# A change to a kernel

A Trainium2 kernel in Tile for eight cores. Each change is traced through the code before it is run; then its result is given, and at the end why.

## The reference

~~~python
import numpy as np
import jax
import jax.numpy as jnp
def _softmax(x, axis=-1):
    return jax.nn.softmax(x, axis=axis)
def _gelu(x):
    return jax.nn.gelu(x, approximate=True)
def _silu(x):
    return jax.nn.silu(x)
def _sigmoid(x):
    return jax.nn.sigmoid(x)
def _layernorm(x, axis=-1, eps=1e-05):
    m = jnp.mean(x, axis=axis, keepdims=True)
    v = jnp.var(x, axis=axis, keepdims=True)
    return (x - m) / jnp.sqrt(v + eps)
def _scatter_add(tgt, idx, src, axis=0):
    return tgt.at[idx].add(src)
def _segment_sum(src, seg, n):
    return jax.ops.segment_sum(src, seg, n)
kernel_name = 'mk_adj_seq_d2_adj_r2_e6bbbb'
def setup_float32(seed: int=0):
    np.random.seed(seed)
    _w = jnp.asarray
    def _rec_inputs():
        import jax
        import jax.numpy as jnp
        _gk = jax.random.key(0)
        x = -0.0005207 + 1.001 * jax.random.normal(jax.random.fold_in(_gk, 1), (128, 64, 128), jnp.float32)
        _a = jax.random.bernoulli(jax.random.fold_in(_gk, 2), 0.0625, (128, 64, 64))
        _a = jnp.logical_or(_a, jnp.swapaxes(_a, -1, -2))
        _a = jnp.logical_or(_a, jnp.eye(64, dtype=bool))
        _af = _a.astype(jnp.float32)
        _af = _af * jax.random.uniform(jax.random.fold_in(_gk, 3), (128, 64, 64), jnp.float32, 0.05, 0.000488281)
        adj = _af
        return (x, adj)
    x, adj = _rec_inputs()
    def _L0_gnn_setup():
        import jax, jax.numpy as jnp
        import numpy as np
        EPS = 0.001
        key = jax.random.key(0)
        k1, k2, k3, k4 = jax.random.split(key, 4)
        B, N, F = (8, 1024, 128)
        x = jax.random.normal(k1, (B, N, F), dtype=jnp.float32)
        a = jax.random.uniform(k2, (B, N, N), dtype=jnp.float32) / N
        W = jax.random.normal(k3, (F, F), dtype=jnp.float32) * (1.0 / np.sqrt(F))
        b = jnp.zeros((F,), dtype=jnp.float32)
        gamma = jnp.ones((F,), dtype=jnp.float32)
        beta = jnp.zeros((F,), dtype=jnp.float32)
        return {'x': x, 'a': a, 'W': W, 'b': b, 'gamma': gamma, 'beta': beta}
    _L0_gnn_all = _L0_gnn_setup()
    _L0_gnn_in = {k: v for k, v in _L0_gnn_all.items() if k in ('W', 'b', 'gamma', 'beta')}
    del _L0_gnn_all
    def _L1_gnn_setup():
        import jax, jax.numpy as jnp
        import numpy as np
        B, N, D, H = (32, 64, 128, 128)
        LN_EPS = 1e-05
        def _mlp(x, W1, b1, g, beta, W2, b2):
            h = x @ W1 + b1
            mu = jnp.mean(h, axis=-1, keepdims=True)
            var = jnp.var(h, axis=-1, keepdims=True)
            h = (h - mu) * jax.lax.rsqrt(var + LN_EPS) * g + beta
            h = jax.nn.gelu(h, approximate=False)
            return h @ W2 + b2
        key = jax.random.key(0)
        ks = jax.random.split(key, 10)
        s = lambda fan_in: 1.0 / np.sqrt(fan_in)
        return {'slots': jax.random.normal(ks[0], (B, N, D), dtype=jnp.float32), 'adjacency': jax.random.uniform(ks[1], (B, N, N), dtype=jnp.float32), 'We1': jax.random.uniform(ks[2], (2 * D, H), minval=-s(2 * D), maxval=s(2 * D), dtype=jnp.float32), 'be1': jnp.zeros((H,), jnp.float32), 'ge': jnp.ones((H,), jnp.float32), 'bge': jnp.zeros((H,), jnp.float32), 'We2': jax.random.uniform(ks[3], (H, D), minval=-s(H), maxval=s(H), dtype=jnp.float32), 'be2': jnp.zeros((D,), jnp.float32), 'Wn1': jax.random.uniform(ks[4], (2 * D, H), minval=-s(2 * D), maxval=s(2 * D), dtype=jnp.float32), 'bn1': jnp.zeros((H,), jnp.float32), 'gn': jnp.ones((H,), jnp.float32), 'bgn': jnp.zeros((H,), jnp.float32), 'Wn2': jax.random.uniform(ks[5], (H, D), minval=-s(H), maxval=s(H), dtype=jnp.float32), 'bn2': jnp.zeros((D,), jnp.float32)}
    _L1_gnn_all = _L1_gnn_setup()
    _L1_gnn_in = {k: v for k, v in _L1_gnn_all.items() if k in ('We1', 'be1', 'ge', 'bge', 'We2', 'be2', 'Wn1', 'bn1', 'gn', 'bgn', 'Wn2', 'bn2')}
    del _L1_gnn_all
    return {'x': x, 'adj': adj, 'L0_gnn_W': _L0_gnn_in['W'], 'L0_gnn_b': _L0_gnn_in['b'], 'L0_gnn_gamma': _L0_gnn_in['gamma'], 'L0_gnn_beta': _L0_gnn_in['beta'], 'L1_gnn_We1': _L1_gnn_in['We1'], 'L1_gnn_be1': _L1_gnn_in['be1'], 'L1_gnn_ge': _L1_gnn_in['ge'], 'L1_gnn_bge': _L1_gnn_in['bge'], 'L1_gnn_We2': _L1_gnn_in['We2'], 'L1_gnn_be2': _L1_gnn_in['be2'], 'L1_gnn_Wn1': _L1_gnn_in['Wn1'], 'L1_gnn_bn1': _L1_gnn_in['bn1'], 'L1_gnn_gn': _L1_gnn_in['gn'], 'L1_gnn_bgn': _L1_gnn_in['bgn'], 'L1_gnn_Wn2': _L1_gnn_in['Wn2'], 'L1_gnn_bn2': _L1_gnn_in['bn2']}
def reference_float32(x, adj, L0_gnn_W, L0_gnn_b, L0_gnn_gamma, L0_gnn_beta, L1_gnn_We1, L1_gnn_be1, L1_gnn_ge, L1_gnn_bge, L1_gnn_We2, L1_gnn_be2, L1_gnn_Wn1, L1_gnn_bn1, L1_gnn_gn, L1_gnn_bgn, L1_gnn_Wn2, L1_gnn_bn2):
    import jax
    import jax.numpy as jnp
    def _L0_gnn_ref(x, a, W, b, gamma, beta):
        import jax, jax.numpy as jnp
        import numpy as np
        EPS = 0.001
        h = jnp.einsum('bnm,bmf->bnf', a, x @ W) + b
        mu = jnp.mean(h, axis=1, keepdims=True)
        var = jnp.var(h, axis=1, keepdims=True)
        hn = (h - mu) * jax.lax.rsqrt(var + EPS) * gamma + beta
        s = hn * jax.nn.sigmoid(hn)
        return s + x
    def _L1_gnn_ref(slots, adjacency, We1, be1, ge, bge, We2, be2, Wn1, bn1, gn, bgn, Wn2, bn2):
        import jax, jax.numpy as jnp
        import numpy as np
        B, N, D, H = (32, 64, 128, 128)
        LN_EPS = 1e-05
        def _mlp(x, W1, b1, g, beta, W2, b2):
            h = x @ W1 + b1
            mu = jnp.mean(h, axis=-1, keepdims=True)
            var = jnp.var(h, axis=-1, keepdims=True)
            h = (h - mu) * jax.lax.rsqrt(var + LN_EPS) * g + beta
            h = jax.nn.gelu(h, approximate=False)
            return h @ W2 + b2
        b, n, d = slots.shape
        ei = jnp.broadcast_to(slots[:, :, None, :], (b, n, n, d))
        ej = jnp.broadcast_to(slots[:, None, :, :], (b, n, n, d))
        edge_feat = jnp.concatenate([ei, ej], axis=-1)
        edge_out = _mlp(edge_feat, We1, be1, ge, bge, We2, be2)
        mask = 1.0 - jnp.eye(n, dtype=slots.dtype)
        w = adjacency * mask
        messages = jnp.einsum('bij,bijd->bid', w, edge_out)
        node_input = jnp.concatenate([slots, messages], axis=-1)
        delta = _mlp(node_input, Wn1, bn1, gn, bgn, Wn2, bn2)
        return slots + delta
    x = _L0_gnn_ref(x, adj, L0_gnn_W, L0_gnn_b, L0_gnn_gamma, L0_gnn_beta)
    x = _L1_gnn_ref(x, adj, L1_gnn_We1, L1_gnn_be1, L1_gnn_ge, L1_gnn_bge, L1_gnn_We2, L1_gnn_be2, L1_gnn_Wn1, L1_gnn_bn1, L1_gnn_gn, L1_gnn_bgn, L1_gnn_Wn2, L1_gnn_bn2)
    return x
_drawn_inputs = setup_float32
def setup_float32(seed=0):
    import zlib
    import numpy as np
    out = dict(_drawn_inputs(seed))
    spreads = {'L0_gnn_b': (0.0, 0.8),
     'L0_gnn_gamma': (1.0, 0.2),
     'L0_gnn_beta': (0.0, 0.1),
     'L1_gnn_be1': (0.0, 0.8),
     'L1_gnn_ge': (1.0, 0.6),
     'L1_gnn_bge': (0.0, 0.8),
     'L1_gnn_be2': (0.0, 0.713),
     'L1_gnn_bn1': (0.0, 0.1),
     'L1_gnn_gn': (1.0, 0.2),
     'L1_gnn_bgn': (0.0, 0.27),
     'L1_gnn_bn2': (0.0, 0.1)}
    factors = {}
    for name, (base, spread) in spreads.items():
        noise = np.random.default_rng([zlib.crc32(name.encode()), seed]).standard_normal(out[name].shape)
        drawn = base * np.exp(spread * noise) if base else spread * noise
        out[name] = jnp.asarray(drawn.astype(out[name].dtype))
    for name, factor in factors.items():
        out[name] = (out[name] * factor).astype(out[name].dtype)
    return out
def setup_inputs():
    return {k: jnp.asarray(v).astype(jnp.bfloat16) for k, v in setup_float32(0).items()}
def reference(**inputs):
    out = reference_float32(**{k: v.astype(jnp.float32) for k, v in inputs.items()})
    return jax.tree.map(lambda v: v.astype(jnp.bfloat16), out)
~~~

## The kernel

This version passes the check below. Lines that stand in the diff are not repeated here, as marked.

~~~python
import concourse.tile as tile
import concourse.bass as bass
from concourse import mybir
BF = mybir.dt.bfloat16
F32 = mybir.dt.float32
I32 = mybir.dt.int32
# ... lines 7 to 13 stand in the diff
def kernel(tc, ins, outs):
    nc = tc.nc
    V, P, S_, T_, SY = nc.vector, nc.gpsimd, nc.scalar, nc.tensor, nc.sync
    from contextlib import ExitStack
    with ExitStack() as es:
        cp = es.enter_context(tc.sbuf_pool(name="cp", bufs=1))
        wk = es.enter_context(tc.sbuf_pool(name="wk", bufs=2))
        sm = es.enter_context(tc.sbuf_pool(name="sm", bufs=4))
        pm = es.enter_context(tc.psum_pool(name="pm", bufs=2))
        pa = es.enter_context(tc.psum_pool(name="pa", bufs=1))
        pw = es.enter_context(tc.psum_pool(name="pw", bufs=3))
        AD = cp.tile([128, NP, 2, 64], BF, name="AD")
        x2 = cp.tile([128, NP, 128], BF, name="x2")
        adv = ins["adj"].rearrange("(t g) n m -> (g n) t m", g=2)
        xv = ins["x"].rearrange("(t g) n k -> (g n) t k", g=2)
        def col(nm):
            return ins[nm].rearrange("(p o) -> p o", o=1)
        def row(nm):
            return ins[nm].rearrange("(o p) -> o p", o=1)
        W = cp.tile([128, 128], BF, name="W")
        We1 = cp.tile([128, 2, 128], BF, name="We1")
        cols = cp.tile([128, 8], BF, name="cols")
        cnames = ["L0_gnn_gamma", "L0_gnn_beta", "L1_gnn_be1", "L1_gnn_ge", "L1_gnn_gn", "L1_gnn_bgn", "L1_gnn_be2"]
        be1r = cp.tile([128, 128], BF, name="be1r")
        We2 = cp.tile([128, 128], BF, name="We2")
        Wn1 = cp.tile([128, 2, 128], BF, name="Wn1")
        Wn2 = cp.tile([128, 128], BF, name="Wn2")
        bn2r = cp.tile([128, 128], BF, name="bn2r")
        BN = cp.tile([128, 128], BF, name="BN")
# ... lines 43 to 126 stand in the diff
            ccol(SY, 5)
        x1T = cp.tile([128, NP, 128], BF, name="x1T")
        WS = cp.tile([128, NP, 128], BF, name="WS")
        BR = cp.tile([128, 128], BF, name="BR")
        W21 = cp.tile([128, 128], BF, name="W21")
        be2z = cp.tile([128, 128], BF, name="be2z")
        ones0 = cp.tile([128, 128], BF, name="ones0")
        e1 = cp.tile([128, 1], F32, name="e1")
        def L0(t0, t1):
            n = t1 - t0
            G = 2 * n
            if t0:
                P.tensor_copy(out=AD[:, t0:t1, 1, :], in_=AD[:, t0:t1, 0, :])
                yield
# ... lines 141 to 192 stand in the diff
        def nodeconsts():
            P.memset(be2z[:], 0.0)
            P.tensor_copy(out=be2z[:, 0:1], in_=cols[:, 6:7])
            P.memset(ones0[:], 0.0)
            P.memset(ones0[:, 0:1], 1.0)
            P.tensor_copy(out=e1[:], in_=ident[:, 1:2])
            P.tensor_copy(out=c32[:], in_=cols[:, 4:6])
            wt = pw.tile([128, 128], BF, name="wt", tag="w")
            T_.transpose(wt[:], We2[:], ident[:])
            we2T = cp.tile([128, 128], BF, name="we2T")
            V.tensor_copy(out=we2T[:], in_=wt[:])
            yield
            pp = pw.tile([128, 256], F32, name="pp", tag="w")
            T_.matmul(pp[:, 0:128], lhsT=we2T[:], rhs=Wn1[:, 1], start=True, stop=True)
            T_.matmul(pp[:, 128:256], lhsT=be2z[:], rhs=Wn1[:, 1], start=True, stop=False)
            T_.matmul(pp[:, 128:256], lhsT=ident[:], rhs=BN[:], start=False, stop=True)
            V.tensor_copy(out=W21[:], in_=pp[:, 0:128])
            V.tensor_copy(out=BR[:], in_=pp[:, 128:256])
            yield
        def wsrows(t0, t1):
            n = t1 - t0
            pp = pw.tile([128, 512], F32, name="pws", tag="w")
            T_.matmul(pp[:, 0:128 * n], lhsT=ones0[:], rhs=Wagg[:, t0:t1].rearrange("p t g b u -> p (t g b u)"), start=True, stop=True)
            V.tensor_scalar(out=WS[:, t0:t1].rearrange("p t n -> p (t n)"), in0=pp[:, 0:128 * n], scalar1=e1[:, 0:1], scalar2=None, op0=A.add)
            yield
        def L1a(t, eng):
            MV = MVb[t % NS]
# ... lines 220 to 225 stand in the diff
            eng.tensor_tensor(out=SQ[:], in0=QP[:], in1=QP[:], op=A.mult)
            QPm = wk.tile([128, 288], BF, name="QPm")
            P.memset(QPm[:, 256:288], 0.0)
            qm = QPm[:, 0:256].rearrange("p (g c) -> p g c", g=2)
            P.tensor_copy(out=qm[:, :, 32:96], in_=QP[:, 0:128].rearrange("p (g c) -> p g c", g=2))
            P.tensor_copy(out=bass.AP(qm.tensor, qm.offset, [list(qm.ap[0]), [128, 2], [96, 2], [1, 32]]),
                          in_=QP[:, 128:256].rearrange("p (g v c) -> p g v c", g=2, v=2))
# ... lines 233 to 274 stand in the diff
            D = Dm[t % 2]
            Rt, Rb = RR[t]
# ... lines 277 to 300 stand in the diff
        pts, Gs = {}, {}
        def smm(k):
            t, g, c = k // 8, (k // 4) % 2, k % 4
            pts[k] = pm.tile([128, 8, 128], F32, name="pt")
            for b in range(8):
                T_.matmul(pts[k][:, b], lhsT=Sb[t % NS][:, g, 8 * c + b], rhs=MVb[t % NS][:, 2 * g + c // 2], start=True, stop=True)
        def gelu(k):
            Gs[k] = wk.tile([128, 8, 128], BF, name="G", bufs=3)
            S_.activation(Gs[k][:], pts[k][:], AF.Gelu)
        def agg(k):
            t, g, c = k // 8, (k // 4) % 2, k % 4
            for b in range(8):
                i = 8 * c + b
                T_.matmul(ags[t][:, g * 64 + 2 * i:g * 64 + 2 * i + 2], lhsT=Gs[k][:, b], rhs=Wagg[:, t, g, i], start=True, stop=True)
        def node(t, cc, recv, every):
            aT = wk.tile([128, 128], BF, name="aT")
            V.tensor_copy(out=aT[:], in_=ags[t])
            yield
            H = AG[:, 2]
            T_.matmul(H, lhsT=x1T[:, t], rhs=Wn1[:, 0], start=True, stop=False)
            T_.matmul(H, lhsT=WS[:, t], rhs=BR[:], start=False, stop=False)
            T_.matmul(H, lhsT=aT[:], rhs=W21[:], start=False, stop=True)
            yield
            Hs = wk.tile([128, 128], F32, name="Hs")
            V.tensor_copy(out=Hs[:], in_=H)
            st = sm.tile([128, 6], F32, name="nst")
            V.bn_stats(out=st[:], in_=Hs[:])
            mv = sm.tile([128, 2], F32, name="nmv")
            V.bn_aggr(out=mv[:], in_=st[:])
            rs = sm.tile([128, 1], F32, name="nrs")
            V.tensor_scalar(out=rs[:], in0=mv[:, 1:2], scalar1=1e-5, scalar2=None, op0=A.add)
            P.tensor_tensor(out=rs[:], in0=rs[:], in1=mhalf[:, 0:1], op=A.pow)
            yield
            hn = wk.tile([128, 128], BF, name="nhn")
            V.tensor_scalar(out=hn[:], in0=Hs[:], scalar1=mv[:, 0:1], scalar2=rs[:, 0:1], op0=A.subtract, op1=A.mult)
            yield
            hT = AG[:, 3].bitcast(BF)[:, 0:128]
            T_.transpose(hT, hn[:], ident[:])
            yield
            gT = wk.tile([128, 128], BF, name="ngT")
            S_.activation(gT[:], hT, AF.Gelu, scale=c32[:, 0:1], bias=c32[:, 1:2])
            yield
            O = AG[:, 2]
            T_.matmul(O, lhsT=x1T[:, t], rhs=ident[:], start=True, stop=False)
            T_.matmul(O, lhsT=gT[:], rhs=Wn2[:], start=False, stop=True)
            yield
            V.tensor_tensor(out=mine[:, t], in0=O, in1=bn2r[:], op=A.add)
            cc.remote_dma_broadcast_einops(every[t][:], mine[:, t], remote_sem=recv[t], repeat="R p f -> S p R f")
            cc.wait_inc(recv[t], 16, acquire=[every[t][:]])
            yield
        def store(t):
            SY.dma_start(out=outs[0].rearrange("(r t g) n d -> t (g n) r d", r=8, t=8)[t], in_=every[t][:])
# ... lines 353 to 369 stand in the diff
            def chain(*gs):
# ... lines 371 to 383 stand in the diff
            with tc.manual_schedule():
                smm(0)
                for k in range(8 * NP):
                    t, c = k // 8, k % 8
                    for e in plan[t]:
                        if e[0] == c:
                            live.append(e)
                    if k + 1 < 8 * NP:
                        smm(k + 1)
                    gelu(k)
                    if k:
                        agg(k - 1)
                    nxt = []
                    for e in live:
                        alive = True
                        for _ in range(e[1]):
                            if next(e[2], "end") == "end":
                                alive = False
                                break
                        if alive:
                            nxt.append(e)
                    live = nxt
                agg(8 * NP - 1)
                for e in live:
                    for _ in e[2]:
                        pass
                for _ in nd(NP - 1):
                    pass
                for _ in chain(store(NP - 2), store(NP - 1)):
                    pass
~~~

## The check

Each version is built for the chip and then run in the instruction-level simulator with its race detector on. The run must end, and the outputs must be finite and agree with the reference within bounds. A version can fail by a data race, a semaphore race, a deadlock, NaN or inf, wrong values, a read of memory that it has not written, or a refusal by the build. The simulator fills memory that was never written with NaN and refuses most reads of bytes that still belong to an earlier tile. Tile gives a tile its slot at its first write; tiles of one tag take their slots in the order in which the code first writes them, while other ready work may be reordered; a deadlock over slots is found when the kernel is built.

## Change 1, to the kernel above

~~~diff
--- before.py
+++ after.py
@@ -7,7 +7,9 @@
 A = mybir.AluOpType
 AF = mybir.ActivationFunctionType
 NP = 8
-MAGIC = float(0x5F3759DF)
+MAGIC = float(0x5F1FFFF9)
+C1 = 0.703952253
+C0 = 0.703952253 * 2.38924456
 def input_shard_spec():
     sh = (("core_a", "core_b", "hbm"), None, None)
     return {"x": sh, "adj": sh}
@@ -43,84 +45,91 @@
         def ccol(eng, q):
             eng.dma_start(out=cols[:, q:q + 1], in_=col(cnames[q]))
         ident = cp.tile([128, 128], BF, name="ident")
-        V.memset(ident[:], 1.0)
-        P.affine_select(out=ident[:], in_=ident[:], compare_op=A.is_equal, fill=0.0, base=0, pattern=[[-1, 128]], channel_multiplier=1)
         warm = cp.tile([128, 1], F32, name="warm")
-        V.memset(warm[:], 0.0)
-        SY.dma_start(out=AD[:, 0:2, 0, :], in_=adv[:, 0:2])
-        S_.dma_start(out=AD[:, 0:2, 1, :], in_=adv[:, 0:2])
-        SY.dma_start(out=x2[:, 0:2], in_=xv[:, 0:2])
-        S_.dma_start(out=W[:], in_=ins["L0_gnn_W"][:, :])
-        SY.dma_start(out=We1[:], in_=ins["L1_gnn_We1"].rearrange("(a k) h -> k a h", a=2))
-        S_.activation(warm[:], warm[:], AF.Gelu)
-        ccol(S_, 0)
-        ccol(SY, 1)
-        SY.dma_start(out=be1r[:], in_=row("L1_gnn_be1").broadcast_to([128, 128]))
-        ccol(S_, 2)
-        ccol(S_, 3)
         AT2 = cp.tile([128, NP, 128], BF, name="AT2")
-        V.memset(AT2[:].rearrange("p a b -> p (a b)").bitcast(F32), 0.0)
         zt = cp.tile([128, 2048], BF, name="zt")
-        V.memset(zt[:].bitcast(F32), 0.0)
         Wagg = cp.tile([128, NP, 2, 32, 2], BF, name="Wagg")
-        P.memset(Wagg[:], 0.0)
-        half = cp.tile([128, 128], BF, name="half")
-        V.memset(half[:], 0.5)
-        V.memset(BN[:], 0.0)
+        half = cp.tile([128, 512], BF, name="half")
         eye = cp.tile([128, 64], BF, name="eye")
-        V.tensor_copy(out=eye[0:64], in_=ident[0:64, 0:64])
-        V.tensor_copy(out=eye[64:128], in_=ident[64:128, 64:128])
         wmask = cp.tile([128, 32], BF, name="wmask")
-        V.memset(wmask[:], 1.0)
-        P.affine_select(out=wmask[0:64], in_=wmask[0:64], compare_op=A.not_equal, fill=0.0, base=0, pattern=[[-2, 32]], channel_multiplier=1)
-        P.affine_select(out=wmask[64:128], in_=wmask[64:128], compare_op=A.not_equal, fill=0.0, base=-1, pattern=[[-2, 32]], channel_multiplier=1)
+        mhalf = cp.tile([128, 8], F32, name="mhalf")
         NS = 3
         Sb = [cp.tile([128, 2, 32, 128], BF, name=f"S{q}") for q in range(NS)]
         MVb = [cp.tile([128, 4, 128], BF, name=f"MV{q}") for q in range(NS)]
         Dm = [nc.dram_tensor(f"Dm{q}", [2, 2, 32, 32, 64], BF) for q in range(2)]
+        gamh = cp.tile([128, 1], F32, name="gamh")
+        beth = cp.tile([128, 1], F32, name="beth")
+        wsum = cp.tile([128, 2], F32, name="wsum")
+        Wc = cp.tile([128, 2, 128], BF, name="Wc")
+        be1h = cp.tile([128, 1], F32, name="be1h")
+        bmean = cp.tile([128, 1], F32, name="bmean")
+        dg = cp.tile([128, 128], BF, name="dg")
+        gef = cp.tile([128, 1], F32, name="gef")
+        c32 = cp.tile([128, 2], F32, name="c32")
         def sconst(q):
             if q:
                 SY.dma_start(out=Sb[q][96:128].rearrange("p a b c -> p (a b c)"), in_=Sb[0][96:128].rearrange("p a b c -> p (a b c)"))
             SY.dma_start(out=MVb[q][96:97], in_=ins["L1_gnn_bge"].rearrange("(a o p) -> a o p", a=1, o=1).broadcast_to([1, 4, 128]))
         def dzero(q):
             SY.dma_start(out=Dm[q][:].rearrange("g v a i j -> (g v a) (i j)"), in_=zt[:])
-        for q in range(NS):
-            P.memset(MVb[q][96:128], 0.0)
-        P.memset(Sb[0][96:128].rearrange("p a b c -> p (a b c)").bitcast(I32), 0x3F803F80)
-        dzero(0)
-        sconst(0)
-        SY.dma_start(out=AD[:, 2:, 0, :], in_=adv[:, 2:])
-        SY.dma_start(out=x2[:, 2:], in_=xv[:, 2:])
-        dzero(1)
-        sconst(1)
-        mhalf = cp.tile([128, 8], F32, name="mhalf")
-        V.memset(mhalf[:], -0.5)
-        gamh = cp.tile([128, 1], F32, name="gamh")
-        V.tensor_scalar(out=gamh[:], in0=cols[:, 0:1], scalar1=0.5, scalar2=None, op0=A.mult)
-        beth = cp.tile([128, 1], F32, name="beth")
-        V.tensor_scalar(out=beth[:], in0=cols[:, 1:2], scalar1=0.5, scalar2=None, op0=A.mult)
-        wsum = cp.tile([128, 2], F32, name="wsum")
-        V.tensor_reduce(out=wsum[:], in_=We1[:], op=A.add, axis=mybir.AxisListType.X)
-        V.tensor_scalar(out=wsum[:], in0=wsum[:], scalar1=1.0 / 128, scalar2=None, op0=A.mult)
-        Wc = cp.tile([128, 2, 128], BF, name="Wc")
-        for a in range(2):
-            V.tensor_scalar(out=Wc[:, a], in0=We1[:, a], scalar1=wsum[:, a:a + 1], scalar2=None, op0=A.subtract)
-        be1h = cp.tile([128, 1], F32, name="be1h")
-        bmean = cp.tile([128, 1], F32, name="bmean")
-        V.tensor_reduce(out=bmean[:], in_=be1r[:], op=A.add, axis=mybir.AxisListType.X)
-        V.scalar_tensor_tensor(out=be1h[:], in0=bmean[:], scalar=-1.0 / 128, in1=cols[:, 2:3], op0=A.mult, op1=A.add)
-        V.tensor_scalar(out=be1h[:], in0=be1h[:], scalar1=0.5, scalar2=None, op0=A.mult)
-        dg = cp.tile([128, 128], BF, name="dg")
-        gef = cp.tile([128, 1], F32, name="gef")
-        V.tensor_scalar(out=gef[:], in0=cols[:, 3:4], scalar1=8.0, scalar2=None, op0=A.mult)
-        V.tensor_scalar(out=dg[:], in0=ident[:], scalar1=gef[:, 0:1], scalar2=None, op0=A.mult)
-        c32 = cp.tile([128, 2], F32, name="c32")
+        def start():
+            SY.dma_start(out=AD[:, 0:1, 0, :], in_=adv[:, 0:1])
+            S_.dma_start(out=AD[:, 0:1, 1, :], in_=adv[:, 0:1])
+            SY.dma_start(out=x2[:, 0:1], in_=xv[:, 0:1])
+            S_.dma_start(out=W[:], in_=ins["L0_gnn_W"][:, :])
+            SY.dma_start(out=We1[:], in_=ins["L1_gnn_We1"].rearrange("(a k) h -> k a h", a=2))
+            ccol(S_, 0)
+            SY.dma_start(out=be1r[:], in_=row("L1_gnn_be1").broadcast_to([128, 128]))
+            ccol(S_, 1)
+            ccol(SY, 2)
+            ccol(S_, 3)
+            SY.dma_start(out=AD[:, 1:, 0, :], in_=adv[:, 1:])
+            SY.dma_start(out=x2[:, 1:], in_=xv[:, 1:])
+            V.memset(ident[:], 1.0)
+            V.memset(warm[:], 0.0)
+            V.memset(wmask[:], 1.0)
+            P.affine_select(out=ident[:], in_=ident[:], compare_op=A.is_equal, fill=0.0, base=0, pattern=[[-1, 128]], channel_multiplier=1)
+            S_.activation(warm[:], warm[:], AF.Gelu)
+            V.memset(AT2[:].rearrange("p a b -> p (a b)").bitcast(F32), 0.0)
+            V.memset(zt[:].bitcast(F32), 0.0)
+            V.memset(half[:], 0.5)
+            V.memset(mhalf[:], -0.5)
+            V.memset(BN[:], 0.0)
+            dzero(0)
+            sconst(0)
+            P.affine_select(out=wmask[0:64], in_=wmask[0:64], compare_op=A.not_equal, fill=0.0, base=0, pattern=[[-2, 32]], channel_multiplier=1)
+            P.affine_select(out=wmask[64:128], in_=wmask[64:128], compare_op=A.not_equal, fill=0.0, base=-1, pattern=[[-2, 32]], channel_multiplier=1)
+            P.memset(Wagg[:].rearrange("p t g b u -> p (t g b u)").bitcast(I32), 0)
+            P.memset(MVb[0][96:128], 0.0)
+            P.tensor_copy(out=eye[0:64], in_=ident[0:64, 0:64])
+            P.tensor_copy(out=eye[64:128], in_=ident[64:128, 64:128])
+            P.memset(Sb[0][96:128].rearrange("p a b c -> p (a b c)").bitcast(I32), 0x3F803F80)
+        def wconsts():
+            V.tensor_scalar(out=gamh[:], in0=cols[:, 0:1], scalar1=0.5, scalar2=None, op0=A.mult)
+            V.tensor_scalar(out=beth[:], in0=cols[:, 1:2], scalar1=0.5, scalar2=None, op0=A.mult)
+            V.tensor_reduce(out=wsum[:], in_=We1[:], op=A.add, axis=mybir.AxisListType.X)
+            yield
+            V.tensor_scalar(out=wsum[:], in0=wsum[:], scalar1=1.0 / 128, scalar2=None, op0=A.mult)
+            V.tensor_reduce(out=bmean[:], in_=be1r[:], op=A.add, axis=mybir.AxisListType.X)
+            yield
+            for a in range(2):
+                V.tensor_scalar(out=Wc[:, a], in0=We1[:, a], scalar1=wsum[:, a:a + 1], scalar2=None, op0=A.subtract)
+            V.scalar_tensor_tensor(out=be1h[:], in0=bmean[:], scalar=-1.0 / 128, in1=cols[:, 2:3], op0=A.mult, op1=A.add)
+            V.tensor_scalar(out=gef[:], in0=cols[:, 3:4], scalar1=8.0, scalar2=None, op0=A.mult)
+            yield
+            V.tensor_scalar(out=be1h[:], in0=be1h[:], scalar1=0.5, scalar2=None, op0=A.mult)
+            V.tensor_scalar(out=dg[:], in0=ident[:], scalar1=gef[:, 0:1], scalar2=None, op0=A.mult)
+            yield
         def late():
-            sconst(2)
+            for q in range(1, NS):
+                P.memset(MVb[q][96:128], 0.0)
+            dzero(1)
+            sconst(1)
             SY.dma_start(out=We2[:], in_=ins["L1_gnn_We2"][:, :])
             SY.dma_start(out=Wn1[:], in_=ins["L1_gnn_Wn1"].rearrange("(a k) h -> k a h", a=2))
             ccol(SY, 6)
             SY.dma_start(out=BN[1:2, :], in_=row("L1_gnn_bn1"))
+            sconst(2)
             SY.dma_start(out=Wn2[:], in_=ins["L1_gnn_Wn2"][:, :])
             SY.dma_start(out=bn2r[:], in_=row("L1_gnn_bn2").broadcast_to([128, 128]))
             ccol(SY, 4)
@@ -141,52 +150,69 @@
             td = pw.tile([128, 4, 128], BF, name="td", tag="w")
             for k in range(n):
                 T_.transpose(td[:, k], AD[:, t0 + k].rearrange("p d m -> p (d m)"), ident[:])
-            V.tensor_copy(out=AT2[0:64, t0:t1, 0:64], in_=td[0:64, 0:n, 0:64])
-            V.tensor_copy(out=AT2[64:128, t0:t1, 64:128], in_=td[64:128, 0:n, 64:128])
+            yield
+            if t0:
+                tds = wk.tile([128, 4, 128], BF, name="tds")
+                V.tensor_copy(out=tds[:, 0:n], in_=td[:, 0:n])
+                yield
+                src, eng = tds, P
+            else:
+                src, eng = td, V
+            eng.tensor_copy(out=AT2[0:64, t0:t1, 0:64], in_=src[0:64, 0:n, 0:64])
+            eng.tensor_copy(out=AT2[64:128, t0:t1, 64:128], in_=src[64:128, 0:n, 64:128])
             yield
             ax = pw.tile([128, 512], F32, name="ax", tag="w")
             for k in range(n):
                 T_.matmul(ax[:, k * 128:(k + 1) * 128], lhsT=x2[:, t0 + k], rhs=AT2[:, t0 + k], start=True, stop=True)
-            axs = wk.tile([128, 512], BF, name="axs")
-            V.tensor_copy(out=axs[:, 0:128 * n], in_=ax[:, 0:128 * n])
-            tdv = td[:].rearrange("p t (g b u) -> p (t g) b u", g=2, u=2)
+            tdv = src[:].rearrange("p t (g b u) -> p (t g) b u", g=2, u=2)
             wav = Wagg[:].rearrange("p t g b u -> p (t g) b u")
             for u in range(2):
                 ps = slice(64 * u, 64 * u + 64)
-                V.tensor_tensor(out=wav[ps, 2 * t0:2 * t1, :, u], in0=tdv[ps, 0:G, :, u],
-                                in1=wmask[ps].unsqueeze(1).broadcast_to([64, G, 32]), op=A.mult)
+                eng.tensor_tensor(out=wav[ps, 2 * t0:2 * t1, :, u], in0=tdv[ps, 0:G, :, u],
+                                  in1=wmask[ps].unsqueeze(1).broadcast_to([64, G, 32]), op=A.mult)
+            yield
+            axs = wk.tile([128, 512], BF, name="axs")
+            V.tensor_copy(out=axs[:, 0:128 * n], in_=ax[:, 0:128 * n])
             yield
             hT = pw.tile([128, 512], F32, name="hT", tag="w")
             T_.matmul(hT[:, 0:128 * n], lhsT=W[:], rhs=axs[:, 0:128 * n], start=True, stop=True)
+            yield
             st = sm.tile([128, 8, 6], F32, name="st")
             mv = sm.tile([128, 8, 2], F32, name="lmv")
             for g in range(G):
                 V.bn_stats(out=st[:, g], in_=hT[:, g * 64:(g + 1) * 64])
             for g in range(G):
                 V.bn_aggr(out=mv[:, g], in_=st[:, g])
-            yield
             s = sm.tile([128, 8], F32, name="ls")[:, 0:G]
             b = sm.tile([128, 8], F32, name="lb")[:, 0:G]
             V.tensor_scalar(out=s, in0=mv[:, 0:G, 1], scalar1=0.001, scalar2=None, op0=A.add)
+            yield
             P.tensor_tensor(out=s, in0=s, in1=mhalf[:, 0:G], op=A.pow)
-            yield
-            V.tensor_scalar(out=s, in0=s, scalar1=gamh[:, 0:1], scalar2=None, op0=A.mult)
+            eng.tensor_scalar(out=s, in0=s, scalar1=gamh[:, 0:1], scalar2=None, op0=A.mult)
+            yield
             V.scalar_tensor_tensor(out=b, in0=mv[:, 0:G, 0], scalar=-1.0, in1=s, op0=A.mult, op1=A.mult)
             V.tensor_scalar(out=b, in0=b, scalar1=beth[:, 0:1], scalar2=None, op0=A.add)
+            hq = wk.tile([128, 8, 64], F32, name="hq")
+            V.tensor_tensor(out=hq[:, 0:G], in0=hT[:, 0:128 * n].rearrange("p (g n) -> p g n", n=64),
+                            in1=s.unsqueeze(2).broadcast_to([128, G, 64]), op=A.mult)
             yield
             hn = wk.tile([128, 8, 64], BF, name="hn")
-            h3 = hT[:].rearrange("p (g n) -> p g n", n=64)
-            for g in range(G):
-                V.tensor_scalar(out=hn[:, g], in0=h3[:, g], scalar1=s[:, g:g + 1], scalar2=b[:, g:g + 1], op0=A.mult, op1=A.add)
-                if g % 2 == 1 and g < G - 1:
-                    yield
+            eng.tensor_tensor(out=hn[:, 0:G], in0=hq[:, 0:G], in1=b.unsqueeze(2).broadcast_to([128, G, 64]), op=A.add)
+            yield
+            if t0:
+                yield
             th = wk.tile([128, 8, 64], BF, name="th")
+            S_.activation(th[:, 0:G], hn[:, 0:G], AF.Tanh)
             xT = pw.tile([128, 4, 128], BF, name="xT", tag="w")
             for k in range(n):
                 T_.transpose(xT[:, k], x2[:, t0 + k], ident[:])
-            S_.activation(th[:, 0:G], hn[:, 0:G], AF.Tanh)
-            yield
-            V.scalar_tensor_tensor(out=th[:, 0:G], in0=th[:, 0:G], scalar=1.0, in1=hn[:, 0:G], op0=A.add, op1=A.mult)
+            yield
+            if t0:
+                P.tensor_tensor(out=th[:, 0:G], in0=th[:, 0:G], in1=hn[:, 0:G], op=A.mult)
+                P.tensor_tensor(out=th[:, 0:G], in0=th[:, 0:G], in1=hn[:, 0:G], op=A.add)
+                yield
+            else:
+                V.scalar_tensor_tensor(out=th[:, 0:G], in0=th[:, 0:G], scalar=1.0, in1=hn[:, 0:G], op0=A.add, op1=A.mult)
             V.tensor_tensor(out=x1T[:, t0:t1].rearrange("p t n -> p (t n)"), in0=th[:, 0:G].rearrange("p g n -> p (g n)"),
                             in1=xT[:, 0:n].rearrange("p t n -> p (t n)"), op=A.add)
             yield
@@ -220,6 +246,7 @@
             qp = pw.tile([128, 256], F32, name="qp", tag="w")
             T_.matmul(qp[:, 0:128], lhsT=Wc[:, 1], rhs=x1T[:, t], start=True, stop=True)
             T_.matmul(qp[:, 128:256], lhsT=Wc[:, 0], rhs=x1T[:, t], start=True, stop=True)
+            yield
             QP = wk.tile([128, 256], BF, name="QP")
             V.tensor_scalar(out=QP[:], in0=qp[:], scalar1=be1h[:, 0:1], scalar2=None, op0=A.add)
             SQ = wk.tile([128, 256], BF, name="SQ")
@@ -233,42 +260,44 @@
             yield
             Q, Pp = QP[:, 0:128], QP[:, 128:256]
             SQQ, SQP = SQ[:, 0:128], SQ[:, 128:256]
-            yield
             vv = pw.tile([128, 256], F32, name="vv", tag="w")
-            for o, (l, r, ls, rs) in enumerate([(Q, Pp, SQQ, SQP), (Pp, Q, SQP, SQQ)]):
-                d = vv[:, o * 128:(o + 1) * 128]
+            hf = half[:, 0:128]
+            dd = [vv[:, o * 128:(o + 1) * 128] for o in range(2)]
+            for d, l, r, ls, rs in [(dd[0], Q, Pp, SQQ, SQP), (dd[1], Pp, Q, SQP, SQQ)]:
                 T_.matmul(d, lhsT=l, rhs=r, start=True, stop=False)
-                T_.matmul(d, lhsT=ls, rhs=half[:], start=False, stop=False)
-                T_.matmul(d, lhsT=half[:], rhs=rs, start=False, stop=True)
+                T_.matmul(d, lhsT=ls, rhs=hf, start=False, stop=False)
+                T_.matmul(d, lhsT=hf, rhs=rs, start=False, stop=True)
+            yield
             VS = wk.tile([128, 128], F32, name="VS")
             for g in range(2):
                 ps = slice(64 * g, 64 * g + 64)
                 V.tensor_scalar(out=VS[ps].rearrange("p (o c) -> p o c", o=2), in0=vv[ps].rearrange("p (o c) -> p o c", o=2)[:, :, 64 * g:64 * g + 64],
                                 scalar1=0.0, scalar2=64e-5, op0=A.max, op1=A.add)
             yield
+            y = wk.tile([128, 128], I32, name="y")
+            u = wk.tile([128, 128], F32, name="u")
+            yf = y[:].bitcast(F32)
+            eng.tensor_scalar(out=y[:], in0=VS[:].bitcast(I32), scalar1=-0.5, scalar2=MAGIC, op0=A.mult, op1=A.add)
             mv = pw.tile([128, 4, 128], F32, name="mv", tag="w")
             for g in range(2):
                 for v in range(2):
                     o = g * 128 + 32 * v
                     T_.matmul(mv[:, 2 * g + v], lhsT=QPm[:, o:o + 128], rhs=dg[:], start=True, stop=True)
-            V.tensor_copy(out=MV[0:96], in_=mv[0:96])
-            y = wk.tile([128, 128], I32, name="y")
-            u = wk.tile([128, 128], F32, name="u")
-            z = wk.tile([128, 128], F32, name="z")
-            yf = y[:].bitcast(F32)
-            eng.tensor_scalar(out=y[:], in0=VS[:].bitcast(I32), scalar1=-0.5, scalar2=MAGIC, op0=A.mult, op1=A.add)
+            yield
             eng.tensor_tensor(out=u[:], in0=yf, in1=yf, op=A.mult)
+            V.tensor_copy(out=MV[0:96, 0:2], in_=mv[0:96, 0:2])
             eng.tensor_tensor(out=u[:], in0=u[:], in1=VS[:], op=A.mult)
-            eng.tensor_scalar(out=z[:], in0=u[:], scalar1=0.375, scalar2=-1.25, op0=A.mult, op1=A.add)
-            eng.tensor_tensor(out=z[:], in0=z[:], in1=u[:], op=A.mult)
-            eng.tensor_scalar(out=z[:], in0=z[:], scalar1=1.875, scalar2=None, op0=A.add)
+            V.tensor_copy(out=MV[0:96, 2:4], in_=mv[0:96, 2:4])
+            eng.tensor_scalar(out=u[:], in0=u[:], scalar1=-C1, scalar2=C0, op0=A.mult, op1=A.add)
             Rt = wk.tile([128, 64, 2], BF, name="Rt")
             Rb = wk.tile([128, 64], BF, name="Rb")
-            eng.tensor_tensor(out=Rb[:], in0=yf[:, 64:128], in1=z[:, 64:128], op=A.mult)
+            eng.tensor_tensor(out=Rb[:], in0=yf[:, 64:128], in1=u[:, 64:128], op=A.mult)
             eng.tensor_tensor(out=Rt[:], in0=yf[:, 0:64].unsqueeze(2).broadcast_to([128, 64, 2]),
-                              in1=z[:, 0:64].unsqueeze(2).broadcast_to([128, 64, 2]), op=A.mult)
+                              in1=u[:, 0:64].unsqueeze(2).broadcast_to([128, 64, 2]), op=A.mult)
             RR[t] = (Rt, Rb)
             yield
+            if eng is P:
+                yield
         RR = {}
         def L1b(t):
             S = Sb[t % NS]
@@ -277,24 +306,47 @@
             T = wk.tile([128, 64, 64], BF, name="T")
             for g in range(2):
                 for v in range(2):
-                    SY.dma_start(out=bass.AP(D[:].tensor, D[:].offset + g * 131072 + v * 65536, [[2048 + 64, 32], [1, 64]]),
-                                 in_=Rb[64 * g + 32 * v:64 * g + 32 * v + 32])
+                    if t or g or v:
+                        SY.dma_start(out=bass.AP(D[:].tensor, D[:].offset + g * 131072 + v * 65536, [[2048 + 64, 32], [1, 64]]),
+                                     in_=Rb[64 * g + 32 * v:64 * g + 32 * v + 32])
+            if t == 0:
+                for h in range(2):
+                    P.tensor_tensor(out=S[0:32, 0, 8 * h:8 * h + 8].rearrange("a b (u j) -> a (b u) j", u=2),
+                                    in0=ident[0:32, 16 * h:16 * h + 16].unsqueeze(2).broadcast_to([32, 16, 64]),
+                                    in1=Rb[0:32].unsqueeze(1).broadcast_to([32, 16, 64]), op=A.mult)
+            def put(v, g, h, n):
+                o = 32 - 32 * v
+                SY.dma_start(out=S[o:o + 64, g, 16 * v + 8 * h:16 * v + 8 * (h + n)].rearrange("p b c -> p (b c)"),
+                             in_=T[64 * g:64 * g + 64, 32 * v + 16 * h:32 * v + 16 * (h + n)].rearrange("p i j -> p (i j)"))
+            def bounce(w, gs):
+                SY.dma_start(out=S[64 * w:64 * w + 32, gs, 16 * w:16 * w + 16].rearrange("a g b c -> a g (b c)"),
+                             in_=D[gs, w].rearrange("g a i j -> a g (i j)"))
             for v in range(2):
                 for h in range(2):
                     i0 = 32 * v + 16 * h
                     V.tensor_tensor(out=T[:, i0:i0 + 16].rearrange("p i (j u) -> p i j u", u=2),
                                     in0=eye[:].rearrange("p (j u) -> p j u", u=2).unsqueeze(1).broadcast_to([128, 16, 32, 2]),
                                     in1=Rt[:, i0:i0 + 16].unsqueeze(2).broadcast_to([128, 16, 32, 2]), op=A.mult)
+                    if t == 0 and v == 0:
+                        put(0, 0, h, 1)
                     if h == 0:
                         yield
                 if v == 0:
-                    for w in range(2):
-                        SY.dma_start(out=S[64 * w:64 * w + 32, :, 16 * w:16 * w + 16].rearrange("a g b c -> a g (b c)"),
-                                     in_=D[:, w].rearrange("g a i j -> a g (i j)"))
-                o = 32 - 32 * v
-                for g in range(2):
-                    SY.dma_start(out=S[o:o + 64, g, 16 * v:16 * v + 16].rearrange("p b c -> p (b c)"),
-                                 in_=T[64 * g:64 * g + 64, 32 * v:32 * v + 32].rearrange("p i j -> p (i j)"))
+                    if t:
+                        put(0, 0, 0, 2)
+                        put(0, 1, 0, 2)
+                        yield
+                        bounce(0, slice(0, 2))
+                        bounce(1, slice(0, 2))
+                    else:
+                        yield
+                        bounce(1, slice(0, 2))
+                else:
+                    put(1, 0, 0, 2)
+                    if t == 0:
+                        put(0, 1, 0, 2)
+                        bounce(0, slice(1, 2))
+                    put(1, 1, 0, 2)
                 yield
         AG = pa.tile([128, 4, 128], F32, name="AG")
         ags = {t: AG[:, t % 2] for t in range(NP)}
@@ -353,17 +405,26 @@
             yield
         mine = cp.tile([128, NP, 128], BF, name="mine")
         every = [cp.tile([128, 8, 128], BF, name=f"every{t}") for t in range(NP)]
-        for _ in L0(0, 1):
-            pass
-        for _ in L1a(0, V):
-            pass
-        for _ in L0(1, 2):
-            pass
-        for _ in L1b(0):
-            pass
-        late()
-        for _ in L1a(1, P):
-            pass
+        def run(g):
+            for _ in g:
+                pass
+        def weave(a, *bs):
+            for _ in a:
+                for b in bs:
+                    next(b, None)
+                yield
+        with tc.manual_schedule():
+            start()
+            wc = wconsts()
+            run(weave(L0(0, 1), wc))
+            run(wc)
+            l0b = L0(1, 4)
+            run(weave(L1a(0, V), l0b))
+            run(weave(L1b(0), l0b, l0b))
+            late()
+            run(l0b)
+            l1 = L1a(1, P)
+            run(l1)
         with tc.collective(replica_groups=[list(range(8))], shared_outs=[e[:] for e in every], sems=NP) as cc:
             def nd(t):
                 return node(t, cc, cc.sems, every)
@@ -371,13 +432,13 @@
                 for g in gs:
                     yield from g
             plan = {t: [] for t in range(NP + 1)}
-            plan[0] = [(0, 1, L1b(1)), (0, 2, L0(2, 4)), (2, 1, nodeconsts()), (4, 1, wsrows(0, 4)), (5, 1, chain(L1a(2, P), L1b(2)))]
-            plan[1] = [(1, 1, nd(0)), (0, 2, L0(4, 6)), (3, 1, chain(L1a(3, P), L1b(3)))]
-            plan[2] = [(1, 1, nd(1)), (0, 2, L0(6, 8)), (2, 1, chain(L1a(4, P), L1b(4))), (6, 1, wsrows(4, 8))]
+            plan[0] = [(0, 1, L1b(1)), (1, 1, chain(L1a(2, P), L1b(2))), (2, 1, nodeconsts()), (3, 1, chain(L0(4, 6), wsrows(4, 6))), (5, 1, wsrows(0, 4))]
+            plan[1] = [(1, 1, nd(0)), (4, 1, chain(L1a(3, P), L1b(3)))]
+            plan[2] = [(1, 1, nd(1)), (3, 1, chain(L1a(4, P), L1b(4))), (2, 1, chain(L0(6, 8), wsrows(6, 8)))]
             for t in range(3, NP):
                 plan[t].append((1, 1, nd(t - 1)))
                 if t + 2 < NP:
-                    plan[t].append((0, 1, chain(L1a(t + 2, P), L1b(t + 2))))
+                    plan[t].append((3, 1, chain(L1a(t + 2, P), L1b(t + 2))))
             for t in range(2, NP):
                 plan[t].append((7, 1, store(t - 2)))
             live = []
~~~

### Trace

1. Hunks in order.
   - MAGIC changes, and C1 and C0 are new.
   - The preamble becomes `start()`, `wconsts()` and a larger `late()`. These touch AD, x2, W, We1, cols, ident, wmask, Wagg, zt, Dm, Sb and MVb, and `half` widens to 512.
   - `L0` gains tds and hq, moves work to P when t0 > 0, and gains yields.
   - `L1a` gets a one-step rsqrt, new yields, and a MV copy in two halves.
   - `L1b` gets `put`, `bounce` and a t == 0 path that fills part of S on P.
   - The driver weaves generators under `manual_schedule`, with a new `plan`.

2. Arithmetic. The new form is y·(C0 − C1·x·y²), with `u` holding x·y² and then the factor. Is it an rsqrt? C0 = C1·2.38924456, so r = y·C1·(2.389 − x·y²), the tuned one-step form. In fp32, MAGIC rounds to 0x5F200000, 7 units off in the bit pattern, which is negligible. `Rt` and `Rb` both read `u` after its final write. Sound.

3. Operands of L0 on P. GpSimd has no PSUM access, as the Trainium skill's PSUM page states. With t0 > 0, `src, eng = tds, P`, and tds is SBUF. The `wav` product reads tds and wmask, and `hn` reads hq and b, all SBUF. The hq product takes hT from PSUM on V with s from SBUF, so there is one PSUM input. The x1T add takes xT from PSUM and th from SBUF. th·hn + hn equals (th + 1)·hn. For n = 3, G = 6 fits the 8-wide tiles and 384 columns fit 512.

4. Is the t == 0 fill of S the same as the bounce? For h, b, u it writes S[a,0,8h+b,64u+j] = ident[a,16h+2b+u]·Rb[a,j]. The bounce supplies D[0,0,a,i,j] with i = a on the diagonal and block i//2. Both place Rb[a,:] at i = a and zero elsewhere. The diagonal DMA for (0,0) is skipped, and `bounce(0, slice(1, 2))` leaves that piece alone.
   The puts for t = 0 are (0,0) in two halves, then (1,0), (0,1), (1,1). For t > 0 they are (0,0), (0,1), then (1,0), (1,1). Every quarter is written, and both bounces occur after the D writes in program order.

5. Do generators finish before their readers are emitted? `L1a` on P has 7 yields and `L1b` has 5 for t > 0, 12 steps in all.
   - The t = 2 chain starts at k = 1 and its last step is k = 12. smm(16) is emitted at k = 15.
   - The t = 3 chain starts at k = 12, so its twelfth step is k = 23, after smm(24) in that same trip. Does smm(24) read what that step writes? It reads g = 0, blocks 0 to 7. The twelfth step writes `put(1, …)`, blocks 16 to 31, first needed by smm(26) at k = 25. Blocks 0 to 15 were supplied by steps 9 and 10.
   - From t = 3 on, a chain starts at 8t+3 and ends at 8t+14, before smm at 8t+15.
   - L0(4,6) starts at k = 3, with x1T at its fifteenth step, k = 17. L1a(4) starts at k = 19. L0(6,8) starts at k = 18 and reaches x1T at k = 32, while L1a(6) starts at k = 35.
   
   No reader precedes its writer here.

6. Tag "w" has 3 slots. Could a first write need a slot whose last reader is emitted later? In the weave of L1a(0) and L0(1,4) the order is qp, td, vv, mv, ax, hT, xT. qp is read at A2 and td at l0b3, before mv and ax. vv is read at A4, before hT at l0b7. hT is last read at l0b10, before xT at l0b13.
   In the main loop, near k = 12 to 17, the order is hT, qp, vv, xT, mv. hT ends at k = 12, and mv at k = 16 reuses qp's slot, read at k = 13. L0(6,8) holds hT over k = 24 to 27 while at most qp joins it. There is no slot cycle.

7. Which constant writes changed places? The old order was memset of `MVb[q][96:128]` for all q, and only then `sconst(0)`, whose body has the line `SY.dma_start(out=MVb[q][96:97], in_=ins["L1_gnn_bge"]…)`. In `late()` the memset of MVb[1] and MVb[2] still precedes `sconst(1)` and `sconst(2)`.
   In `start()` the order is `dzero(0)`, `sconst(0)`, the two `wmask` selects, the Wagg memset, and then `P.memset(MVb[0][96:128], 0.0)`.

8. Question: does the memset land after the DMA on row 96 of MVb[0]? The DMA is traced first, so the overlap on partition 96 is a write-after-write dependence: the memset waits for the DMA and then zeroes partitions 96 to 127, row 96 included. It is ordered, so no race is reported, and zeros are initialised, so nothing unwritten is read.
   Does anything restore the row? `sconst(0)` is called only in `start()`, and `L1a` writes only `MV[0:96, …]`. No printed line writes MVb[0] row 96 again.

9. Consequence. `smm` multiplies S by MV over 128 partitions. Rows 96 to 127 of S are the bf16 ones from the 0x3F803F80 memset, so row 96 of MV carries bge as the bias before `gelu(k)`. With t % 3 == 0, that is t = 0, 3, 6, the bias is now zero. These are 3 of 8 pairs on every core, finite but missing L1_gnn_bge.

10. Is it large enough to see? The setup draws bge with spread 0.8, so it is not zero. A node has about 7.7 neighbours with mean weight near 0.025, about 0.2 in total. Dropping a bias of 0.8 inside gelu shifts edge outputs by roughly 0.3, the messages by roughly 0.05, and the node output by one or a few hundredths over all rows of those pairs. The bounds are not printed. The error is systematic over 3/8 of the output, while the reference was deliberately given a visible bge.

11. Remaining places. `sconst(1)` and `sconst(2)` copy Sb[0][96:128] after its memset. `dzero(1)` precedes L1b(1). c32, e1 and ones0 are written in `nodeconsts` from k = 2, and `wsrows(0, 4)` at k = 5 and nd(0) at k = 9 come later. `wconsts` is run to its end before L1a(0) reads Wc and be1h. cols 0 to 3 are loaded in `start()`. SBUF growth is a few KiB, from tds, hq and half.

12. Ranking. The only fault found is the zeroing of bge in MVb[0], certain in every schedule because the two writes are ordered. Slots, emission order, engines and the new S fill all close. The forecast is that the run ends cleanly and the output comparison fails on wrong values; the doubt left is whether the bounds are loose enough to admit the shift.

Verdict before the run: it gives wrong values (chance of passing: 12 in 100).

### Result

The version gave wrong values.

~~~text
AssertionError: relative error 2.296300e-02 > 2e-2
assert 0.022963003130387856 < 0.02
~~~

## Trying a fix

Steps 7 to 9 found it. In the message 2.296300e-02 is the measured relative error and 2e-2 its bound. The repair must let `sconst(0)` write row 96 last; moving the one memset of `MVb[0]` above it does so, and `late()` already has that order.

~~~diff
--- before.py
+++ after.py
@@ -96,4 +96,5 @@
             V.memset(mhalf[:], -0.5)
             V.memset(BN[:], 0.0)
+            P.memset(MVb[0][96:128], 0.0)
             dzero(0)
             sconst(0)
@@ -101,5 +102,4 @@
             P.affine_select(out=wmask[64:128], in_=wmask[64:128], compare_op=A.not_equal, fill=0.0, base=-1, pattern=[[-2, 32]], channel_multiplier=1)
             P.memset(Wagg[:].rearrange("p t g b u -> p (t g b u)").bitcast(I32), 0)
-            P.memset(MVb[0][96:128], 0.0)
             P.tensor_copy(out=eye[0:64], in_=ident[0:64, 0:64])
             P.tensor_copy(out=eye[64:128], in_=ident[64:128, 64:128])
~~~

The DMA of `L1_gnn_bge` now follows the memset on partition 96, so pairs 0, 3 and 6 regain their bias, while rows 97 to 127 stay zero. No tile or slot is added. The memset waits for nothing that waits for it. The remaining doubt is numerical: the one-step rsqrt and the extra bf16 roundings in `L0` may use up part of the 2e-2 bound, though their share should be small beside a missing bias. Chance of passing: 90 in 100.

The patched version passed the check.

The run confirms that the order of the two writes kept the version over the bound; the patched version was not run on a chip. The patch cures the fault. Its one added wait, of the bias load for the memset, is needed. It gives up only the memset's later turn on `P`, now ahead of the `wmask` and `Wagg` work. The run does not tell how much of the bound the one-step rsqrt and the `L0` roundings use.

## Why change 1 failed

The deciding rule is that of two overlapping writes the later one in the code stands, because Tile tracks the overlap and enforces that order. It comes from the code and from Tile's tracking. Before the change, the memsets of `MVb` all stood ahead of the first `sconst` call, and that alone protected the row. A chip would be harmed too, since the wrong order is itself enforced.

The trace in hindsight. Steps 7 to 9 decided it, and they hold.

Step 6 is false in "at most `qp` joins it". L1a(4) starts at k = 19, so `mv` is first written at k = 23 and read at k = 24, when `hT` of L0(6,8) is first written; `mv` joins too. The slots still suffice.

Step 10 says "about 7.7 neighbours"; 63 × 0.1211 is about 7.6. Its size estimate was a guess, and the bound was not printed.

The first result settles the doubt over the bound, which was exceeded narrowly. The patched version's pass shows that the new arithmetic, with the bias back in place, stays inside it.

To carry over. When writes are reordered, for each buffer cleared by one write and then partly filled by another, check that the clearing write still comes first in the code; Tile will faithfully enforce the wrong order as well.
